# A change to a kernel

A Trainium2 kernel in Tile for eight cores. Each change is traced through the code before it is run; then its result is given, and at the end why.

## The inputs

From the reference program:

~~~python
kernel_name = 'mk_adj_preln_d4_adj_r2_cc2d4e'
~~~

The reference program's inputs, by name, type and shape, before any split over the cores:

~~~text
x: bfloat16 [8, 1024, 128]
adj: bfloat16 [8, 1024, 1024]
L0_gnn_eps: bfloat16 [1]
L0_gnn_W1: bfloat16 [128, 256]
L0_gnn_b1: bfloat16 [256]
L0_gnn_W2: bfloat16 [256, 128]
L0_gnn_b2: bfloat16 [128]
L1_gnn_W: bfloat16 [128, 128]
L1_gnn_b: bfloat16 [128]
L2_gnn_W_q: bfloat16 [128, 128]
L2_gnn_W_k: bfloat16 [128, 128]
L2_gnn_W_v: bfloat16 [128, 128]
L2_gnn_W_e: bfloat16 [8, 1]
L2_gnn_W_o: bfloat16 [128, 128]
L3_gnn_W: bfloat16 [4, 128, 128]
L3_gnn_w1: bfloat16 [4, 128]
L3_gnn_b1: bfloat16 [4]
L3_gnn_w2: bfloat16 [4, 128]
L3_gnn_b2: bfloat16 [4]
L3_gnn_alpha: bfloat16 [4]
L3_gnn_bias: bfloat16 [4, 128]
~~~

## The kernel

This version passes the check below. Lines that stand in the diff are not repeated here, as marked.

~~~python
import concourse.bass as bass
import concourse.tile as tile
from concourse import mybir
from concourse.masks import make_identity
from concourse.kernels.custom_comms.mesh import tile_mesh_allgather_device
F32 = mybir.dt.float32
BF = mybir.dt.bfloat16
ALU = mybir.AluOpType
ACT = mybir.ActivationFunctionType
AX = mybir.AxisListType
P = 128
NT = 8
N = 1024
D = 128
HW = 512
def input_shard_spec():
    core = ("core_a", "core_b", "hbm")
    return {"x": (core, None, None), "adj": (core, None, None)}
def kernel(tc, ins, outs):
    nc = tc.nc
    out = outs[0]
    from contextlib import ExitStack
    with ExitStack() as st:
        cp = st.enter_context(tc.tile_pool(name="const", bufs=1))
        wk = st.enter_context(tc.tile_pool(name="work", bufs=2))
        sm = st.enter_context(tc.tile_pool(name="small", bufs=4))
        ps = st.enter_context(tc.tile_pool(name="psum", bufs=1, space=bass.MemoryType.PSUM))
        ET_ = mybir.EngineType
        yb, every = body(tc, nc, ins, out, cp, wk, sm, ps, lambda: tc.manual_schedule(engines={ET_.PE, ET_.Activation, ET_.DVE}))
        gather(tc, nc, out, yb, every)
def body(tc, nc, ins, out, cp, wk, sm, ps, manual):
    V, S, G, T = nc.vector, nc.scalar, nc.gpsimd, nc.tensor
    def big(dt=F32, shape=None):
        return ps.tile(shape or [P, 1024], dt, name="S", tag="S", bufs=3)
    def small(dt=F32, shape=None, tag=None):
        return ps.tile(shape or [P, 512], dt, name="A", tag="A", bufs=2)
    idb = cp.tile([P, P], BF, name="idb")
    make_identity(nc, idb[:])
    ones = cp.tile([P, P], BF, name="ones")
    G.memset(ones[:], 1.0)
    epsc = cp.tile([P, 1], F32, name="epsc")
    V.memset(epsc[:], 1e-5)
    wrm = cp.tile([P, HW], BF, name="wrm")
    V.memset(wrm[:], 0.001)
    S.preload_act_table_set("natural_log_exp_and_others")
    xb = cp.tile([P, NT, D], BF, name="xb", tag="xb")
    xin = ins["x"][0].rearrange("(a p b) d -> p a b d", a=2, p=P, b=4)
    adj = ins["adj"][0].rearrange("(a p b) m -> a b p m", a=2, p=P, b=4)
    adjN = cp.tile([P, NT, N], BF, name="adjN", tag="adjN")
    W1 = cp.tile([P, 256], BF, name="W1")
    W2 = cp.tile([P, 2, D], BF, name="W2")
    L1W = cp.tile([P, D], BF, name="L1W")
    Wqkvo = cp.tile([P, 4, D], BF, name="Wqkvo")
    W3 = cp.tile([P, 4, D], BF, name="W3")
    sv = cp.tile([P, 23], BF, name="sv")
    b2 = cp.tile([P, D], BF, name="b2")
    l1b = cp.tile([P, D], BF, name="l1b")
    biasb = cp.tile([P, 512], BF, name="biasb")
    w12 = cp.tile([P, 2, 4], BF, name="w12")
    def ld(o, i):
        nc.sync.dma_start(out=o, in_=i)
    def lda(t):
        ld(adjN[:, t, :], adj[t // 4, t % 4])
    ld(xb[:].rearrange("p (a b) d -> p a b d", a=2), xin)
    lda(0)
    ld(sv[:, 0:1], ins["L0_gnn_eps"][:].partition_broadcast(P))
    lda(1)
    ld(sv[:, 1:3], ins["L0_gnn_b1"].rearrange("(k p) -> p k", p=P))
    lda(2)
    ld(b2[:], ins["L0_gnn_b2"][:].partition_broadcast(P))
    lda(3)
    ld(W1[:], ins["L0_gnn_W1"][:, :])
    lda(4)
    ld(W2[:], ins["L0_gnn_W2"].rearrange("(k p) d -> p k d", p=P))
    lda(5)
    lda(6)
    lda(7)
    ld(L1W[:], ins["L1_gnn_W"][:, :])
    for i, nm in enumerate(("q", "k", "v", "o")):
        ld(Wqkvo[:, i, :], ins["L2_gnn_W_" + nm][:, :])
    ld(l1b[:], ins["L1_gnn_b"][:].partition_broadcast(P))
    ld(sv[:, 3:11], ins["L2_gnn_W_e"].rearrange("h o -> (h o)").partition_broadcast(P))
    ld(sv[:, 11:15], ins["L3_gnn_alpha"][:].partition_broadcast(P))
    ld(sv[:, 15:19], ins["L3_gnn_b1"][:].partition_broadcast(P))
    ld(sv[:, 19:23], ins["L3_gnn_b2"][:].partition_broadcast(P))
    ld(W3[:], ins["L3_gnn_W"].rearrange("h f o -> f h o"))
    ld(w12[:, 0, :], ins["L3_gnn_w1"].rearrange("h o -> o h"))
# ... lines 88 to 103 stand in the diff
        rs = sm.tile([P, NT], F32, name="rs")
        S.activation(rs[:, :nt], lnv[:, :nt], ACT.Exp, scale=-0.5)
        return rs
    def ln_nm(mv, rs, t0, nt, extra=None):
        if extra is not None:
            V.tensor_tensor(rs[:, :nt], rs[:, :nt], extra[:, t0:t0 + nt], op=ALU.mult)
        nm = sm.tile([P, NT], F32, name="nm")
        V.scalar_tensor_tensor(nm[:, :nt], mv[:, :nt, 0], -1.0, rs[:, :nt], op0=ALU.mult, op1=ALU.mult)
        return nm
    def ln_apply(dst, src, t0, nt, rs, nm, nact=2):
        ys = []
        for k in range(nt):
            t = t0 + k
            if k < nact:
                S.activation(dst[:, t, 0:D], src[:, t, :], ACT.Relu, bias=nm[:, k:k + 1], scale=rs[:, k:k + 1])
            else:
                y = sm.tile([P, D], F32, name="lny")
                V.tensor_scalar(y[:], src[:, t, :], rs[:, k:k + 1], nm[:, k:k + 1], op0=ALU.mult, op1=ALU.add)
                ys.append((t, y))
        for t, y in ys:
            V.tensor_scalar(dst[:, t, 0:D], y[:], 0.0, None, op0=ALU.max)
    h0 = cp.tile([P, NT, D], BF, name="h0", tag="hA")
    adjT = cp.tile([P, NT, N], BF, name="adjT")
    svf = cp.tile([P, 23], F32, name="svf")
    eps1, we, al = svf[:, 0:1], svf[:, 3:11], svf[:, 11:15]
    b1 = svf[:, 1:3]
    epsI = cp.tile([P, P], BF, name="epsI")
    weI = cp.tile([P, 8, P], BF, name="weI")
    wT = cp.tile([P, 5, D], BF, name="wT")
    o1 = cp.tile([P, 2, N], BF, name="o1", tag="zp")
    h1 = cp.tile([P, NT, D], BF, name="h1")
    h0T = cp.tile([P, N], BF, name="h0T", tag="h0T")
    deg = cp.tile([P, NT], F32, name="deg")
    dpos = cp.tile([P, NT], F32, name="dpos")
    dinv = cp.tile([P, NT], F32, name="dinv")
    amax = cp.tile([P, NT], BF, name="amax")
    G.tensor_copy(out=svf[:, 0:3], in_=sv[:, 0:3])
    G.tensor_tensor(xs[:], xb[:], b2[:].unsqueeze(1).to_broadcast([P, NT, D]), op=ALU.add)
    def colblk(a, t, b):
        return a[:, t, :].rearrange("p (a q b) -> p a b q", a=2, q=P, b=4)[:, b // 4, b % 4, :]
    def Tst(t):
        pt = small(BF, [P, NT, P])
        for b in range(NT):
            T.transpose(pt[:, b, :], colblk(adjN, t, b), idb[:])
        return pt
    def Tev(t, pt):
        if t % 2 == 0:
            S.copy(out=adjT[:, :, t * P:(t + 1) * P], in_=pt[:])
        else:
            V.tensor_copy(out=adjT[:, :, t * P:(t + 1) * P], in_=pt[:])
    pag = big()
    pdb = big(F32, [P, 2, 512])
    pcc = big(F32, [P, NT, D])
    def Ast(c):
        c0 = c * 256
        pa = pag[:, c0:c0 + 256]
        for m in range(NT):
            T.matmul(pa, lhsT=h0[:, m, :], rhs=adjT[:, m, c0:c0 + 256], start=(m == 0), stop=(m == NT - 1))
            if m < 2:
                T.matmul(pag[:, c0 + m * P:c0 + (m + 1) * P], lhsT=h0[:, 2 * c + m, :], rhs=epsI[:], start=False, stop=False, skip_group_check=True)
    def Aev(c):
        c0 = c * 256
        S.copy(out=h0T[:, c0:c0 + 256], in_=pag[:, c0:c0 + 256])
    def Dmm(c):
        for t in (2 * c, 2 * c + 1):
            for m in range(NT):
                T.matmul(pdb[:, 0, t:t + 1], lhsT=adjT[:, m, t * P:(t + 1) * P], rhs=ones[:, 0:1], start=(m == 0), stop=(m == NT - 1))
    def Dst():
        V.tensor_scalar(deg[:], pdb[:, 0, 0:NT], 1.0, None, op0=ALU.add)
        V.tensor_scalar(dpos[:], deg[:], 0.0, None, op0=ALU.is_gt)
        V.tensor_scalar(dinv[:], deg[:], 1e-18, None, op0=ALU.max)
        S.activation(dinv[:], dinv[:], ACT.Ln)
        S.activation(dinv[:], dinv[:], ACT.Exp, scale=-0.5)
    def Dfin():
        V.tensor_tensor(dinv[:], dinv[:], dpos[:], op=ALU.mult)
    def Bst(c):
        c0 = c * 256
        pa = pdb[:, 1, :].rearrange("p (k n) -> p k n", k=2)
        for k in range(2):
            T.matmul(pa[:, k, :], lhsT=W1[:, k * P:(k + 1) * P], rhs=h0T[:, c0:c0 + 256], start=True, stop=True)
        S.activation(o1[:, 0, c0:c0 + 256], pa[:, 0, :], ACT.Relu, bias=b1[:, 0:1])
        V.tensor_scalar(o1[:, 1, c0:c0 + 256], pa[:, 1, :], b1[:, 1:2], 0.0, op0=ALU.add, op1=ALU.max)
    def Cst(c):
        cs = slice(2 * c, 2 * c + 2)
        for t in (2 * c, 2 * c + 1):
            for k in range(2):
                T.matmul(pcc[:, t, :], lhsT=o1[:, k, t * P:(t + 1) * P], rhs=W2[:, k, :], start=(k == 0), stop=(k == 1))
        V.tensor_tensor(xs[:, cs, :], xs[:, cs, :], pcc[:, cs, :], op=ALU.add)
    def Mx(t):
        m1 = wk.tile([P, 512], BF, name="m1")
        V.tensor_tensor(m1[:], adjN[:, t, 0:512], adjN[:, t, 512:1024], op=ALU.max)
        m2 = wk.tile([P, 256], BF, name="m2")
        V.tensor_tensor(m2[:], m1[:, 0:256], m1[:, 256:512], op=ALU.max)
        V.reduce_max(amax[:, t:t + 1], m2[:], axis=AX.X)
    qkw = cp.tile([P, 2, 2, 4, 32], BF, name="qkw")
    G.memset(qkw[:], 0.0)
    wTr = wT[:].rearrange("p w (g h d) -> p w g h d", g=2, h=4)
    a1T = cp.tile([P, N], BF, name="a1T", tag="aggT")
    h2 = cp.tile([P, NT, D], BF, name="h2", tag="hA")
    h2T = cp.tile([P, N], BF, name="h2T")
    qk = cp.tile([P, 2, 2, N], BF, name="qk", tag="qk")
    vx = cp.tile([P, NT, 8, 17], BF, name="vx")
    maskT = cp.tile([P, NT, N], BF, name="maskT")
    def mask(j):
        V.tensor_scalar(maskT[:, j, :], adjT[:, j, :], 0.0, None, op0=ALU.not_equal)
    def warm(n, ps_):
        for _ in range(n):
            T.matmul(ps_, lhsT=wrm[:, 0:P], rhs=wrm[:], start=True, stop=True)
    def early():
        warm(8, pdb[:, 1, :])
        p0 = Tst(0)
        p1 = Tst(1)
        m0 = ln_bn(xb, 0, 4)
        s0 = ln_rs(m0, 4)
        m1 = ln_bn(xb, 4, 4)
        n0 = ln_nm(m0, s0, 0, 4)
        ln_apply(h0, xb, 0, 4, s0, n0)
        s1 = ln_rs(m1, 4)
        warm(2, pdb[:, 1, :])
        Tev(0, p0)
        n1 = ln_nm(m1, s1, 4, 4)
        Tev(1, p1)
        ln_apply(h0, xb, 4, 4, s1, n1)
        p2 = Tst(2)
        p3 = Tst(3)
        V.scalar_tensor_tensor(epsI[:], idb[:], eps1, idb[:], op0=ALU.mult, op1=ALU.add)
        Tev(2, p2)
        Tev(3, p3)
        Ast(0)
        p4 = Tst(4)
        Aev(0)
        p5 = Tst(5)
        Tev(4, p4)
        Tev(5, p5)
        Bst(0)
        Ast(1)
        p6 = Tst(6)
        Aev(1)
        Cst(0)
        p7 = Tst(7)
# ... lines 244 to 277 stand in the diff
                T.matmul(pa1[:, nh * HW:(nh + 1) * HW], lhsT=h1[:, m, :], rhs=adjT[:, m, nh * HW:(nh + 1) * HW], start=(m == 0), stop=(m == NT - 1))
            if m < 7:
                T.matmul(pa1[:, m * P:(m + 1) * P], lhsT=h1[:, m, :], rhs=idb[:], start=False, stop=False, skip_group_check=True)
            if m == 6:
# ... lines 282 to 287 stand in the diff
            agg1(m)
        V.tensor_scalar(qkw[:, 0, :, :, 0:16], wTr[:, 0], 0.25, None, op0=ALU.mult)
        V.tensor_copy(out=qkw[:, 1, :, :, 0:16], in_=wTr[:, 1])
        for j in range(5):
            mask(j)
        Mx(0)
        V.tensor_copy(out=a1T[:, 0:HW], in_=pa1[:, 0:HW])
        S.copy(out=a1T[:, HW:N], in_=pa1[:, HW:N])
        pl1 = big(F32, [P, NT, D])
        def W1st(hf):
            for t in range(hf * 4, hf * 4 + 4):
                T.matmul(pl1[:, t, :], lhsT=a1T[:, t * P:(t + 1) * P], rhs=wT[:, 4, :], start=True, stop=True)
        def l1t(hf, a, b, tmp=None):
            t0 = hf * 4
            if tmp is None:
                tmp = wk.tile([P, 4, D], F32, name="l1tmp", bufs=1)
            for t in range(t0 + a, t0 + b):
                V.scalar_tensor_tensor(tmp[:, t - t0, :], pl1[:, t, :], dinv[:, t:t + 1], l1b[:], op0=ALU.mult, op1=ALU.add)
            return tmp
        def l1x(hf, tmp):
# ... lines 308 to 315 stand in the diff
        warm(12, pdb[:, 1, :])
        t1_ = l1t(1, 0, 2)
        nA = ln_nm(mA, sA, 0, 4)
        ln_apply(h2, xs, 0, 4, sA, nA, 2)
        l1t(1, 2, 4, t1_)
        transpose_rows(h2T, h2, 0, 4)
        l1x(1, t1_)
        mB = ln_bn(xs, 4, 4)
        qkst(0, 0)
        sB = ln_rs(mB, 4)
        vst(0)
        nB = ln_nm(mB, sB, 4, 4)
        ln_apply(h2, xs, 4, 4, sB, nB, 2)
    G.tensor_copy(out=svf[:, 3:23], in_=sv[:, 3:23])
    for h in range(8):
        G.tensor_scalar(weI[:, h, :], idb[:], we[:, h:h + 1], None, op0=ALU.mult)
    G.memset(vx[:, :, :, 16:17], 1.0)
    def transpose_rows(dst, src, t0, nt, act=False):
        pt = small(BF, [P, NT, P])
        for t in range(t0, t0 + nt):
            T.transpose(pt[:, t - t0, :], src[:, t, 0:D], idb[:])
        (S.copy if act else V.tensor_copy)(out=dst[:, t0 * P:(t0 + nt) * P], in_=pt[:, :nt, :].rearrange("p a b -> p (a b)"))
    def qkst(hf, g):
        sl = slice(hf * HW, (hf + 1) * HW)
        pa = big(F32, [P, 2, 512])
        for w in range(2):
            T.matmul(pa[:, w, :], lhsT=qkw[:, w, g].rearrange("p h d -> p (h d)"), rhs=h2T[:, sl], start=True, stop=True)
        if g == 0:
            V.tensor_copy(out=qk[:, g, 0, sl], in_=pa[:, 0])
            S.copy(out=qk[:, g, 1, sl], in_=pa[:, 1])
        else:
            S.copy(out=qk[:, g, :, sl], in_=pa[:])
    def vst(hf):
        pa = small(F32, [P, 4, 8, 16])
        for q in range(4):
            t = hf * 4 + q
            T.matmul(pa[:, q].rearrange("p h d -> p (h d)"), lhsT=h2T[:, t * P:(t + 1) * P], rhs=wT[:, 2, :], start=True, stop=True)
        V.tensor_copy(out=vx[:, hf * 4:hf * 4 + 4, :, 0:16], in_=pa[:])
    amd = cp.tile([P, NT, P], BF, name="amd", tag="zm")
    amB = cp.tile([P, N], BF, name="amB", tag="h0T")
    dfT = cp.tile([P, NT, N], BF, name="dfT", tag="adjN")
    MT = cp.tile([P, NT, N], BF, name="MT")
    ET = cp.tile([P, NT, N], BF, name="ET")
    W3T = cp.tile([P, 4, D], BF, name="W3T")
    ww1 = cp.tile([P, 4, P], BF, name="ww1")
    ww1f = cp.tile([P, 4], F32, name="ww1f")
    ww2 = cp.tile([P, 4], BF, name="ww2")
    w3s = cp.tile([P, 4, D], BF, name="w3s")
    w3a = cp.tile([P, 4, D], BF, name="w3a")
    oma = cp.tile([P, 4], F32, name="oma")
    i4 = cp.tile([P, 4, P], BF, name="i4")
    G.tensor_copy(out=i4[:], in_=idb[:].unsqueeze(1).to_broadcast([P, 4, P]))
    row0 = cp.tile([P, P], BF, name="row0")
    G.memset(row0[:], 0.0)
    G.memset(row0[0:1, :], 1.0)
    qI = cp.tile([P, P], BF, name="qI")
    bsum = cp.tile([P, 4], F32, name="bsum")
    h3 = cp.tile([P, NT, D + 1], BF, name="h3")
    G.memset(h3[:, :, D:D + 1], 1.0)
    h3T = cp.tile([P, N], BF, name="h3T")
    fts = cp.tile([P, NT, 4, D + 1], BF, name="fts")
    rB = cp.tile([P, 4, N], BF, name="rB")
    tj = cp.tile([P, NT, 4], F32, name="tj")
    vj = cp.tile([P, NT, 4], F32, name="vj")
    def w3prep1():
        pw = small(BF, [P, NT, P])
        for h in range(4):
            T.transpose(pw[:, h, :], W3[:, h, :], idb[:])
        V.tensor_copy(out=W3T[:], in_=pw[:, 0:4, :])
    def w3prep2():
        pf = small(F32, [P, 2, 4])
        for w in range(2):
            for h in range(4):
                T.matmul(pf[:, w, h:h + 1], lhsT=W3T[:, h, :], rhs=w12[:, w, h:h + 1], start=True, stop=True)
        V.tensor_copy(out=ww1f[:], in_=pf[:, 0, :])
        V.tensor_copy(out=ww2[:], in_=pf[:, 1, :])
        G.tensor_copy(out=ww1[:], in_=ww1f[:].unsqueeze(2).to_broadcast([P, 4, P]))
    def w3prep3():
        V.tensor_scalar(oma[:], al, -1.0, 1.0, op0=ALU.mult, op1=ALU.add)
        for h in range(4):
            V.tensor_scalar(w3s[:, h, :], W3[:, h, :], oma[:, h:h + 1], None, op0=ALU.mult)
    def w3prep4():
        for h in range(4):
            V.tensor_scalar(w3a[:, h, :], W3[:, h, :], al[:, h:h + 1], None, op0=ALU.mult)
        V.tensor_scalar(qI[:], idb[:], 0.25, None, op0=ALU.mult)
        V.tensor_tensor(bsum[:], svf[:, 15:19], svf[:, 19:23], op=ALU.add)
    def amx1():
        G.tensor_copy(out=amd[:], in_=amax[:].unsqueeze(2).to_broadcast([P, NT, P]))
    def amx2(hf):
        pm = small()
        for t in range(4):
            T.matmul(pm[:, t * P:(t + 1) * P], lhsT=amd[:, hf * 4 + t, :], rhs=idb[:], start=True, stop=True)
        V.tensor_copy(out=amB[:, hf * HW:(hf + 1) * HW], in_=pm[:])
    def dft(j):
        G.tensor_tensor(dfT[:, j, :], adjT[:, j, :], amB[:], op=ALU.subtract)
    def mtq(j):
        S.activation(MT[:, j, 0:HW], dfT[:, j, 0:HW], ACT.Exp, scale=1e9)
    fill = {}
    def at(step, f):
        fill.setdefault(step, []).append(f)
    at(0, lambda: transpose_rows(h2T, h2, 4, 4, act=True))
    at(1, lambda: qkst(1, 0))
    at(1, lambda: vst(1))
    at(1, lambda: mask(5))
    at(2, lambda: (mask(6), mask(7)))
    at(3, lambda: qkst(0, 1))
    at(5, lambda: qkst(1, 1))
    for i, st_ in enumerate((4, 6, 7, 9, 10, 12, 13)):
        at(st_, lambda t=1 + i: Mx(t))
    at(5, w3prep1)
    at(8, w3prep2)
    at(8, w3prep3)
    at(11, w3prep4)
    at(14, amx1)
    at(16, lambda: amx2(0))
    at(17, lambda: (amx2(1), [dft(j) for j in range(NT)]))
    for j in range(4):
        at(24 + j, lambda j=j: mtq(j))
    for i in range(5):
        at(27 + i, lambda i=i: prework(i // 2, i % 2, True))
# ... lines 436 to 496 stand in the diff
        epi = None
        cur = {}
        def flush_av():
            ih, g, j, ws = pends.pop(0)
# ... lines 501 to 518 stand in the diff
            for g in range(2):
                for j in range(NT):
                    prs = [big(F32, [P, 2, 512]) for _ in range(2)]
                    for hh in range(4):
                        T.matmul(prs[hh // 2][:, hh % 2, :], lhsT=weI[:, g * 4 + hh, :], rhs=adjT[:, j, isl], start=True, stop=False)
# ... lines 524 to 534 stand in the diff
                        S.activation(e[:], prs[pr][:], ACT.Exp)
                        w = wk.tile([P, 2, 512], BF, name="w", tag="w", bufs=6)
# ... lines 537 to 565 stand in the diff
        off = [0, 129, 512, 641]
        for j in range(NT):
# ... lines 568 to 658 stand in the diff
def gather(tc, nc, out, yb, every):
    qs = [nc.scalar, nc.sync]
    tile_mesh_allgather_device(tc, every[:], yb[:].rearrange("p t d -> p (t d)"), "R P F -> S P R F", replica_groups=[list(range(8))])
    ov = out.rearrange("r (a p b) d -> r p a (b d)", a=2, p=P, b=4)
    for r in range(8):
        qs[r % 2].dma_start(out=ov[r], in_=every[:, r, :].rearrange("p (a f) -> p a f", a=2))
~~~

## The check

Each version is built for the chip and then run in the instruction-level simulator with its race detector on. The run must end, and the outputs must be finite and agree with the reference within bounds. A version can fail by a data race, a semaphore race, a deadlock, NaN or inf, wrong values, a read of memory that it has not written, or a refusal by the build. The simulator fills memory that was never written with NaN and refuses most reads of bytes that still belong to an earlier tile. Tile gives a tile its slot at its first write; tiles of one tag take their slots in the order in which the code first writes them, while other ready work may be reordered; a deadlock over slots is found when the kernel is built.

## Change 1, to the kernel above

~~~diff
--- before.py
+++ after.py
@@ -88,16 +88,20 @@
     ld(w12[:, 1, :], ins["L3_gnn_w2"].rearrange("h o -> o h"))
     ld(biasb[:], ins["L3_gnn_bias"].rearrange("h o -> (h o)").partition_broadcast(P))
     xs = cp.tile([P, NT, D], F32, name="xs")
-    def ln_bn(src, t0, nt):
-        mv = sm.tile([P, NT, 2], F32, name="mv")
+    def ln_bn1(src, t0, nt):
         bss = []
         for t in range(t0, t0 + nt):
-            bs = sm.tile([P, 6], F32, name="bs", bufs=5)
+            bs = sm.tile([P, 6], F32, name="bs", bufs=9)
             V.bn_stats(out=bs[:], in_=src[:, t, :])
             bss.append(bs)
-        for k in range(nt):
+        return bss
+    def ln_ag(bss):
+        mv = sm.tile([P, NT, 2], F32, name="mv")
+        for k in range(len(bss)):
             V.bn_aggr(out=mv[:, k, :], in_=bss[k][:])
         return mv
+    def ln_bn(src, t0, nt):
+        return ln_ag(ln_bn1(src, t0, nt))
     def ln_rs(mv, nt):
         lnv = sm.tile([P, NT], F32, name="lnv")
         S.activation(lnv[:, :nt], mv[:, :nt, 1], ACT.Ln, bias=epsc[:])
@@ -244,34 +248,37 @@
         Tev(6, p6)
         Tev(7, p7)
         Bst(1)
+        bA = ln_bn1(xs, 0, 2)
         Ast(2)
-        Dmm(0)
         Aev(2)
         Cst(1)
+        Dmm(0)
+        Bst(2)
+        bA += ln_bn1(xs, 2, 2)
+        Ast(3)
+        Aev(3)
         Dmm(1)
-        Bst(2)
-        Ast(3)
+        Cst(2)
+        Bst(3)
         Dmm(2)
-        mA = ln_bn(xs, 0, 4)
-        Aev(3)
         Dmm(3)
-        Cst(2)
+        bB = ln_bn1(xs, 4, 2)
         Dst()
-        Bst(3)
+        mA = ln_ag(bA)
         sA = ln_rs(mA, 4)
-        warm(4, pdb[:, 1, :])
+        Dfin()
+        Cst(3)
+        nA = ln_nm(mA, sA, 0, 4, dinv)
         pw = small(BF, [P, NT, P])
         T.transpose(pw[:, 4, :], L1W[:], idb[:])
         for i in range(4):
             T.transpose(pw[:, i, :], Wqkvo[:, i, :], idb[:])
-        Dfin()
-        Cst(3)
-        warm(6, pdb[:, 1, :])
-        nA = ln_nm(mA, sA, 0, 4, dinv)
+        warm(3, pdb[:, 1, :])
         ln_apply(h1, xs, 0, 4, sA, nA, 3)
-        mB = ln_bn(xs, 4, 4)
+        bB += ln_bn1(xs, 6, 2)
+        mB = ln_ag(bB)
+        sB = ln_rs(mB, 4)
         S.copy(out=wT[:], in_=pw[:, 0:5, :])
-        sB = ln_rs(mB, 4)
         pa1 = big()
         def agg1(m):
             for nh in range(2):
@@ -282,6 +289,7 @@
                 T.matmul(pa1[:, 7 * P:8 * P], lhsT=h1[:, 7, :], rhs=idb[:], start=False, stop=False, skip_group_check=True)
         for m in range(4):
             agg1(m)
+        warm(4, pdb[:, 1, :])
         nB = ln_nm(mB, sB, 4, 4, dinv)
         ln_apply(h1, xs, 4, 4, sB, nB)
         for m in range(4, NT):
@@ -308,8 +316,8 @@
             hs = slice(hf * 4, hf * 4 + 4)
             V.scalar_tensor_tensor(xs[:, hs, :], tmp[:], 0.0, xs[:, hs, :], op0=ALU.max, op1=ALU.add)
         W1st(0)
+        t0_ = l1t(0, 0, 4)
         W1st(1)
-        t0_ = l1t(0, 0, 4)
         l1x(0, t0_)
         mA = ln_bn(xs, 0, 4)
         sA = ln_rs(mA, 4)
@@ -436,61 +444,97 @@
     def epilogue(ih, att):
         t0 = ih * 4
         last = ih == 1
-        pt = small(BF, [P, 4, P])
+        ts = slice(t0, t0 + 4)
+        cs = slice(t0 * P, (t0 + 4) * P)
+        pt = small(BF, [P, NT, P])
         for q in range(4):
             T.transpose(pt[:, q, :], att[:, q, :], idb[:])
-        aT = wk.tile([P, 4, P], BF, name="aT")
-        V.tensor_copy(out=aT[:], in_=pt[:])
+        yield
+        aT = wk.tile([P, 4, P], BF, name="aT", bufs=1)
+        V.tensor_copy(out=aT[:], in_=pt[:, 0:4, :])
         yield
         po = small(F32, [P, 4, D])
         for q in range(4):
             T.matmul(po[:, q, :], lhsT=aT[:, q, :], rhs=wT[:, 3, :], start=True, stop=True)
-        V.tensor_tensor(xs[:, t0:t0 + 4, :], xs[:, t0:t0 + 4, :], po[:], op=ALU.add)
+        yield
+        V.tensor_tensor(xs[:, ts, :], xs[:, ts, :], po[:], op=ALU.add)
         yield
         mv = ln_bn(xs, t0, 4)
         yield
         rs = ln_rs(mv, 4)
+        yield
         nm = ln_nm(mv, rs, t0, 4)
         ln_apply(h3, xs, t0, 4, rs, nm, 2 if last else 0)
-        yield
-        transpose_rows(h3T, h3, t0, 4)
-        G.tensor_scalar(xs[:, t0:t0 + 4, :], xs[:, t0:t0 + 4, :], -1.0, None, op0=ALU.add)
+        G.tensor_scalar(xs[:, ts, :], xs[:, ts, :], -1.0, None, op0=ALU.add)
+        yield
+        yield
+        pt = small(BF, [P, NT, P])
+        for q in range(4):
+            T.transpose(pt[:, q, :], h3[:, t0 + q, 0:D], idb[:])
+        yield
+        V.tensor_copy(out=h3T[:, cs], in_=pt[:, 0:4, :].rearrange("p a b -> p (a b)"))
         yield
         pf2 = small(F32, [P, 4, 4])
         for q in range(4):
-            t = t0 + q
-            T.matmul(pf2[:, q, :], lhsT=h3T[:, t * P:(t + 1) * P], rhs=ww2[:], start=True, stop=True)
-        S.activation(vj[:, t0:t0 + 4, :], pf2[:], ACT.Exp, scale=0.2)
+            T.matmul(pf2[:, q, :], lhsT=h3T[:, (t0 + q) * P:(t0 + q + 1) * P], rhs=ww2[:], start=True, stop=True)
+        if last:
+            prb = [big(F32, [P, 2, 512]) for _ in range(2)]
+            for h in range(4):
+                T.matmul(prb[h // 2][:, h % 2, :], lhsT=ww1[:, h, :], rhs=h3T[:, cs], start=True, stop=True)
+        yield
+        S.activation(vj[:, ts, :], pf2[:], ACT.Exp, scale=0.2)
         f2b = sm.tile([P, 4, 4], F32, name="f2b")
         V.tensor_tensor(f2b[:], pf2[:], bsum[:].unsqueeze(1).to_broadcast([P, 4, 4]), op=ALU.add)
-        S.activation(tj[:, t0:t0 + 4, :], f2b[:], ACT.Exp, scale=0.8)
-        V.tensor_copy(out=fts[:, t0:t0 + 4, :, D:D + 1], in_=vj[:, t0:t0 + 4, :].unsqueeze(3))
-        yield
+        S.activation(tj[:, ts, :], f2b[:], ACT.Exp, scale=0.8)
+        V.tensor_copy(out=fts[:, ts, :, D:D + 1], in_=vj[:, ts, :].unsqueeze(3))
+        yield
+        if last:
+            pfb = [big(F32, [P, 2, 512])]
         for h in range(4):
-            pp = small(F32, [P, 512])
-            T.matmul(pp[:], lhsT=ww1[:, h, :], rhs=h3T[:, t0 * P:(t0 + 4) * P], start=True, stop=True)
-            S.activation(rB[:, h, t0 * P:(t0 + 4) * P], pp[:], ACT.Exp, scale=0.8)
-            if h % 2:
+            if not last:
+                pp = small(F32, [P, 512])
+                T.matmul(pp[:], lhsT=ww1[:, h, :], rhs=h3T[:, cs], start=True, stop=True)
                 yield
-        for t in range(t0, t0 + 4):
-            pp = small(F32, [P, 4, D])
-            pf_ = pp[:].rearrange("p h d -> p (h d)")
-            T.matmul(pf_, lhsT=h3T[:, t * P:(t + 1) * P], rhs=w3a[:].rearrange("p h d -> p (h d)"), start=True, stop=False)
-            T.matmul(pf_, lhsT=row0[:], rhs=biasb[:], start=False, stop=True)
-            V.tensor_tensor(fts[:, t, :, 0:D], pp[:], vj[:, t, :].unsqueeze(2).to_broadcast([P, 4, D]), op=ALU.mult)
-            if t % 2:
+                S.activation(rB[:, h, cs], pp[:], ACT.Exp, scale=0.8)
                 yield
-    def unit_dve(ih, h, jp, name, tag, bufs, pool=False):
+        for q in range(4):
+            t = t0 + q
+            if last:
+                if q == 2:
+                    yield
+                    S.activation(rB[:, 0:2, cs], prb[0][:], ACT.Exp, scale=0.8)
+                    S.activation(rB[:, 2:4, cs], prb[1][:], ACT.Exp, scale=0.8)
+                    yield
+                    pfb.append(big(F32, [P, 2, 512]))
+                pp = pfb[q // 2][:, q % 2, :]
+            else:
+                pt_ = small(F32, [P, 512])
+                pp = pt_[:]
+            T.matmul(pp, lhsT=h3T[:, t * P:(t + 1) * P], rhs=w3a[:].rearrange("p h d -> p (h d)"), start=True, stop=False)
+            T.matmul(pp, lhsT=row0[:], rhs=biasb[:], start=False, stop=True)
+            if not last:
+                yield
+                V.tensor_tensor(fts[:, t, :, 0:D], pp.rearrange("p (h d) -> p h d", h=4), vj[:, t, :].unsqueeze(2).to_broadcast([P, 4, D]), op=ALU.mult)
+                yield
+        if last:
+            yield
+            for q in range(4):
+                V.tensor_tensor(fts[:, t0 + q, :, 0:D], pfb[q // 2][:, q % 2, :].rearrange("p (h d) -> p h d", h=4), vj[:, t0 + q, :].unsqueeze(2).to_broadcast([P, 4, D]), op=ALU.mult)
+            yield
+    def unit_u(ih, h, jp):
         isl = slice(ih * HW, (ih + 1) * HW)
         u = wk.tile([P, 2, 512], BF, name="u", tag="e", bufs=4)
         for k in range(2):
             V.tensor_scalar(u[:, k, :], rB[:, h, isl], tj[:, jp * 2 + k, h:h + 1], 1.0, op0=ALU.mult, op1=ALU.max)
+        return u
+    def unit_w(ih, jp, u, name, tag, bufs, pool=False):
+        isl = slice(ih * HW, (ih + 1) * HW)
         w = wk.tile([P, 2, 512], BF, name=name, tag=tag, bufs=bufs)
         (G if pool else V).tensor_tensor(w[:], u[:], MT[:, jp * 2:jp * 2 + 2, isl], op=ALU.mult)
         return w
     pre = {}
     def prework(h, jp, pool=False):
-        pre[h, jp] = unit_dve(0, h, jp, "wa", "wa", 8, pool)
+        pre[h, jp] = unit_w(0, jp, unit_u(0, h, jp), "wa", "wa", 8, pool)
     with manual():
         early()
         pends = []
@@ -501,18 +545,16 @@
             if j == 0:
                 cur["pA"] = small(F32, [P, 4, 4, 17])
                 if g == 0:
-                    cur["att"] = wk.tile([P, 4, D], BF, name="att")
+                    cur["att"] = wk.tile([P, 4, D], BF, name="att", bufs=1)
             pA, att = cur["pA"], cur["att"]
             for hh in range(4):
                 for it in range(4):
                     T.matmul(pA[:, it, hh, :], lhsT=ws[hh // 2][:, hh % 2, it * P:(it + 1) * P], rhs=vx[:, j, g * 4 + hh, :], start=(j == 0 and hh == 0 and it == 0), stop=(j == NT - 1), skip_group_check=True)
-            if j == NT - 1:
-                rc = sm.tile([P, 4, 4, 1], F32, name="rc")
-                V.reciprocal(rc[:], pA[:, :, :, 16:17])
-                V.tensor_tensor(att[:, :, g * 64:(g + 1) * 64].rearrange("p a (h d) -> p a h d", h=4), pA[:, :, :, 0:16], rc[:].to_broadcast([P, 4, 4, 16]), op=ALU.mult)
-                if g == 1:
-                    return epilogue(ih, att)
-            return None
+            return (ih, g, pA, att) if j == NT - 1 else None
+        def normalise(ih, g, pA, att):
+            rc = sm.tile([P, 4, 4, 1], F32, name="rc")
+            V.reciprocal(rc[:], pA[:, :, :, 16:17])
+            V.tensor_tensor(att[:, :, g * 64:(g + 1) * 64].rearrange("p a (h d) -> p a h d", h=4), pA[:, :, :, 0:16], rc[:].to_broadcast([P, 4, 4, 16]), op=ALU.mult)
         step = 0
         for ih in range(2):
             isl = slice(ih * HW, (ih + 1) * HW)
@@ -524,11 +566,9 @@
                     for hh in range(4):
                         r = 32 * hh
                         T.matmul(prs[hh // 2][:, hh % 2, :], lhsT=qk[r:r + 32, g, 1, j * P:(j + 1) * P], rhs=qk[r:r + 32, g, 0, isl], start=False, stop=True, tile_position=(r, 0))
-                    ne = None
-                    if len(pends) == 2:
-                        ne = flush_av()
-                        if ne is not None:
-                            epi = ne
+                    done = flush_av() if len(pends) == 2 else None
+                    if epi is not None:
+                        next(epi, None)
                     ws = []
                     for pr in range(2):
                         e = wk.tile([P, 2, 512], BF, name="e", tag="e", bufs=4)
@@ -537,29 +577,57 @@
                         V.tensor_tensor(w[:], e[:], maskT[:, j, isl].unsqueeze(1).to_broadcast([P, 2, 512]), op=ALU.mult)
                         ws.append(w)
                     pends.append((ih, g, j, ws))
-                    if epi is not None and ne is None and next(epi, 1) == 1:
+                    if epi is not None and next(epi, 1) == 1:
                         epi = None
+                    if done:
+                        normalise(*done)
+                        if done[1] == 1:
+                            epi = epilogue(done[0], done[3])
+                            cur["skip"] = True
                     for f in fill.get(step, []):
                         f()
+                    if cur.pop("skip", False):
+                        pass
                     step += 1
+                    if done and done[1] == 1:
+                        first = epi
+                        def lead(gen):
+                            yield
+                            yield from gen
+                        epi = lead(first)
         flush_av()
-        epi = flush_av()
-        n = 0
-        jm = 0
+        for _ in epi or ():
+            pass
+        normalise(*flush_av())
+        epi = epilogue(1, cur["att"])
+        def mt(j):
+            sl_ = slice(0, N) if j >= 4 else slice(HW, N)
+            S.activation(MT[:, j, sl_], dfT[:, j, sl_], ACT.Exp, scale=1e9)
         todo = [(h, jp) for h in range(4) for jp in range(2)][5:]
+        next(epi)
+        for j in range(6):
+            mt(j)
+        next(epi)
+        next(epi)
+        u0 = unit_u(0, *todo[0])
+        next(epi)
+        next(epi)
+        next(epi)
+        mt(6)
+        pre[todo[0]] = unit_w(0, todo[0][1], u0, "wa", "wa", 8)
+        next(epi)
+        next(epi)
+        next(epi)
+        u1 = unit_u(0, *todo[1])
+        next(epi)
+        next(epi)
+        mt(7)
+        pre[todo[1]] = unit_w(0, todo[1][1], u1, "wa", "wa", 8)
+        next(epi)
+        u2 = unit_u(0, *todo[2])
+        pre[todo[2]] = unit_w(0, todo[2][1], u2, "wa", "wa", 8)
         for _ in epi:
-            n += 1
-            if todo and n >= 1:
-                prework(*todo.pop(0))
-            if jm < NT and n not in (3, 5, 6):
-                sl_ = slice(0, N) if jm >= 4 else slice(HW, N)
-                S.activation(MT[:, jm, sl_], dfT[:, jm, sl_], ACT.Exp, scale=1e9)
-                jm += 1
-        for jm in range(jm, NT):
-            sl_ = slice(0, N) if jm >= 4 else slice(HW, N)
-            S.activation(MT[:, jm, sl_], dfT[:, jm, sl_], ACT.Exp, scale=1e9)
-        for q_ in todo:
-            prework(*q_)
+            pass
         base = cp.tile([P, NT, 4, D], BF, name="base", tag="qk")
         GT = cp.tile([P, N], BF, name="GT", tag="aggT")
         yb = cp.tile([P, NT, D], BF, name="yb", tag="xb")
@@ -568,91 +636,125 @@
             S.activation(ET[:, j, :], dfT[:, j, :], ACT.Exp)
         def view4(pz):
             return pz[:].rearrange("p (b f) -> p b f", b=2)[:, :, 0:258].rearrange("p b (q f) -> p b q f", q=2)
-        def gstage(ih):
+        gs = {}
+        def g1(ih):
             pg = big()
+            gs["pg", ih] = pg
             for j in range(NT):
                 for q in range(4):
                     t = ih * 4 + q
                     T.matmul(pg[:, off[q]:off[q] + 129], lhsT=ET[:, j, t * P:(t + 1) * P], rhs=h3[:, j, :], start=(j == 0 and q in (0, 2)), stop=(j == NT - 1), skip_group_check=True)
+        def g2(ih):
+            pg = gs["pg", ih]
             rg = sm.tile([P, 2, 2, 1], F32, name="rg")
             V.reciprocal(rg[:], view4(pg)[:, :, :, 128:129])
             gn = wk.tile([P, 4, D], BF, name="gn", bufs=1)
             V.tensor_tensor(gn[:].rearrange("p (b q) d -> p b q d", b=2), view4(pg)[:, :, :, 0:128], rg[:].to_broadcast([P, 2, 2, 128]), op=ALU.mult)
+            gs["gn", ih] = gn
+        def g3(ih):
             pt = small(BF, [P, NT, P])
             for q in range(4):
-                T.transpose(pt[:, q, :], gn[:, q, :], idb[:])
+                T.transpose(pt[:, q, :], gs["gn", ih][:, q, :], idb[:])
             S.copy(out=GT[:, ih * HW:(ih + 1) * HW], in_=pt[:, 0:4, :].rearrange("p a b -> p (a b)"))
-            for q in range(4):
-                t = ih * 4 + q
-                pb = small()
-                T.matmul(pb[:], lhsT=GT[:, t * P:(t + 1) * P], rhs=w3s[:].rearrange("p h d -> p (h d)"), start=True, stop=False)
-                T.matmul(pb[:], lhsT=h3T[:, t * P:(t + 1) * P], rhs=i4[:].rearrange("p h d -> p (h d)"), start=False, stop=True)
-                S.copy(out=base[:, t].rearrange("p h d -> p (h d)"), in_=pb[:])
+        def g4(ih, q):
+            t = ih * 4 + q
+            pb = small()
+            T.matmul(pb[:], lhsT=GT[:, t * P:(t + 1) * P], rhs=w3s[:].rearrange("p h d -> p (h d)"), start=True, stop=False)
+            T.matmul(pb[:], lhsT=h3T[:, t * P:(t + 1) * P], rhs=i4[:].rearrange("p h d -> p (h d)"), start=False, stop=True)
+            S.copy(out=base[:, t].rearrange("p h d -> p (h d)"), in_=pb[:])
         zps = {}
-        def fin1(ih, h, pz):
+        def fin1(ih, h):
+            pz = zps["pz", ih, h]
             sc = sm.tile([P, 2, 2, 1], F32, name="sc")
             V.reciprocal(sc[:], view4(pz)[:, :, :, 128:129])
-            zs = wk.tile([P, 4, D], BF, name="zs")
+            zs = wk.tile([P, 4, D], BF, name="zs", bufs=3)
             for q in range(4):
                 S.activation(zs[:, q, :], pz[:, off[q]:off[q] + 128], ACT.Copy, scale=sc[:, q // 2, q % 2, :])
-            zps["zs", h] = zs
-        def fin2(ih, h, pz):
+            zps["zs", ih, h] = zs
+        def fin2(ih, h):
             z = wk.tile([P, 4, D], BF, name="z")
-            V.tensor_tensor(z[:], zps["zs", h][:], base[:, ih * 4:ih * 4 + 4, h, :], op=ALU.add)
+            V.tensor_tensor(z[:], zps["zs", ih, h][:], base[:, ih * 4:ih * 4 + 4, h, :], op=ALU.add)
             ez = wk.tile([P, 4, D], BF, name="ez")
             S.activation(ez[:], z[:], ACT.Exp)
-            zps["z", h], zps["ez", h] = z, ez
-        def fin3(ih, h, pz):
+            zps["z", ih, h], zps["ez", ih, h] = z, ez
+        def fin3(ih, h):
             if h == 0:
                 zps["p"] = cp.tile([P, 4, 4, D], BF, name="zp", tag="zp", bufs=1)
                 zps["m"] = cp.tile([P, 4, 4, D], BF, name="zm", tag="zm", bufs=1)
                 zps["y"] = small()
             zp, zm, py = zps["p"], zps["m"], zps["y"]
-            V.tensor_scalar(zp[:, h], zps["z", h][:], 0.0, None, op0=ALU.max)
-            V.tensor_scalar(zm[:, h], zps["ez", h][:], 1.0, None, op0=ALU.min)
+            V.tensor_scalar(zp[:, h], zps["z", ih, h][:], 0.0, None, op0=ALU.max)
+            V.tensor_scalar(zm[:, h], zps["ez", ih, h][:], 1.0, None, op0=ALU.min)
             T.matmul(py[:], lhsT=qI[:], rhs=zp[:, h].rearrange("p q d -> p (q d)"), start=(h == 0), stop=False)
             T.matmul(py[:], lhsT=qI[:], rhs=zm[:, h].rearrange("p q d -> p (q d)"), start=False, stop=(h == 3))
             if h == 3:
                 V.tensor_tensor(yb[:, ih * 4:ih * 4 + 4, :], xs[:, ih * 4:ih * 4 + 4, :], py[:].rearrange("p (q d) -> p q d", q=4), op=ALU.add)
-        def mains(pz, h, jp, w, first, last):
-            for k in range(2):
-                j = jp * 2 + k
-                for q in range(4):
-                    T.matmul(pz[:, off[q]:off[q] + 129], lhsT=w[:, k, q * P:(q + 1) * P], rhs=fts[:, j, h, :], start=(first and k == 0 and q in (0, 2)), stop=(last and k == 1), skip_group_check=True)
-        evs = {}
-        lastp = [0]
-        pos = [0]
-        def tick():
-            for f in evs.pop(pos[0], []):
+        def mains(ih, h, seq):
+            pz = big()
+            zps["pz", ih, h] = pz
+            for n_, jp in enumerate(seq):
+                w = W[ih, h, jp]
+                for k in range(2):
+                    j = jp * 2 + k
+                    for q in range(4):
+                        T.matmul(pz[:, off[q]:off[q] + 129], lhsT=w[:, k, q * P:(q + 1) * P], rhs=fts[:, j, h, :], start=(n_ == 0 and k == 0 and q in (0, 2)), stop=(n_ == 3 and k == 1), skip_group_check=True)
+        W = {(0, h, jp): pre[h, jp] for h in range(4) for jp in range(2)}
+        U0 = [(0, 1, 2, 1), (0, 0, 2, 0), (0, 0, 3, 0), (0, 1, 3, 0), (0, 3, 2, 1), (0, 2, 2, 0), (0, 2, 3, 0), (0, 3, 3, 0)]
+        U1 = [(0, 0, 1), (0, 1, 0), (1, 0, 1), (0, 2, 0), (0, 3, 0), (1, 1, 0), (2, 0, 1), (1, 2, 0), (1, 3, 0), (2, 1, 0), (3, 0, 1), (2, 2, 0), (2, 3, 0), (3, 1, 0), (3, 2, 0), (3, 3, 0)]
+        units = U0 + [(1,) + u_ for u_ in U1]
+        ev = {}
+        def at3(pos, f, *a_):
+            ev.setdefault(pos, []).append(lambda: f(*a_))
+        at3(3, mains, 0, 0, (0, 1, 2, 3))
+        at3(3, g1, 0)
+        at3(4, fin1, 0, 0)
+        at3(4, mains, 0, 1, (0, 1, 3, 2))
+        at3(5, g2, 0)
+        at3(6, fin1, 0, 1)
+        at3(6, g3, 0)
+        at3(7, mains, 0, 2, (0, 1, 2, 3))
+        at3(7, g4, 0, 0)
+        at3(7, g4, 0, 1)
+        at3(8, g4, 0, 2)
+        at3(8, g4, 0, 3)
+        at3(8, fin1, 0, 2)
+        at3(8, mains, 0, 3, (0, 1, 3, 2))
+        at3(9, fin2, 0, 0)
+        at3(9, g1, 1)
+        at3(10, fin1, 0, 3)
+        at3(10, fin3, 0, 0)
+        at3(10, fin2, 0, 1)
+        at3(11, g2, 1)
+        at3(11, fin3, 0, 1)
+        at3(11, fin2, 0, 2)
+        at3(12, fin3, 0, 2)
+        at3(12, g3, 1)
+        at3(12, fin2, 0, 3)
+        at3(13, fin3, 0, 3)
+        at3(13, g4, 1, 0)
+        at3(13, g4, 1, 1)
+        at3(14, g4, 1, 2)
+        at3(14, g4, 1, 3)
+        for h, p_ in ((0, 13), (1, 17), (2, 21), (3, 24)):
+            at3(p_, mains, 1, h, (1, 2, 3, 0))
+            at3(p_ + 1, fin1, 1, h)
+            at3(p_ + 2, fin2, 1, h)
+            at3(p_ + 3, fin3, 1, h)
+        pu = None
+        n = 0
+        while n < len(units) or pu is not None or ev:
+            if n < len(units):
+                u_ = units[n]
+                nu = (u_, unit_u(*u_[:3]))
+            else:
+                nu = None
+            if pu is not None:
+                (ih, h, jp, pool), u = pu
+                W[ih, h, jp] = unit_w(ih, jp, u, "w3", "w", 6, bool(pool))
+            pu = nu
+            for f in ev.pop(n, []):
                 f()
-            pos[0] += 1
-        for ih in range(2):
-            for h in range(4):
-                order = [2, 3] if ih == 0 else [0, 1, 2, 3]
-                ws = {jp: pre[h, jp] for jp in range(2)} if ih == 0 else {}
-                usepool = order[0] if h < 3 else None
-                for jp in order:
-                    ws[jp] = unit_dve(ih, h, jp, "w3", "w", 6, pool=(jp == usepool))
-                    tick()
-                pz = big()
-                seq = [jp for jp in range(4) if jp != usepool]
-                if usepool is not None:
-                    seq.append(usepool)
-                for n_, jp in enumerate(seq):
-                    mains(pz, h, jp, ws[jp], n_ == 0, n_ == 3)
-                if ih == 0 and h == 1:
-                    gstage(0)
-                p = max(pos[0], lastp[0] + 1)
-                if ih == 0 and h < 2:
-                    p = 4 + h
-                lastp[0] = p
-                args = (ih, h, pz)
-                for k_, f in enumerate((fin1, fin2, fin3)):
-                    evs.setdefault(p + k_ + 1, []).append(lambda f=f, args=args: f(*args))
-                if ih == 0 and h == 3:
-                    evs.setdefault(p + 3, []).append(lambda: gstage(1))
-        while evs:
-            tick()
+            n += 1
     qs = [nc.scalar, nc.sync]
     every = cp.tile([P, 8, NT * D], BF, name="every", tag="adjN")
     return yb, every
~~~

### Trace

1. Hunks in order.
   - Statistics: `ln_bn` splits into `ln_bn1` and `ln_ag`; tag `bs` goes from 5 to 9 buffers.
   - `early`: `Dmm`, `Cst`, `Bst` and the statistics of `xs` are re-ordered; the `warm` counts on `pdb[:, 1, :]` change; `sB` moves before the `wT` copy; `l1t(0, 0, 4)` moves between the two `W1st`.
   - `epilogue`: many more yields. The last one uses `prb` and `pfb` (PSUM tag `S`, 3 slots); `aT` drops to 1 buffer; `unit_dve` becomes `unit_u` plus `unit_w`.
   - Attention loop: `att` drops to 1 buffer, `normalise` moves after the mask products, `epi` advances twice a step.
   - Tail: explicit `next(epi)` calls and `mt`.
   - Last stage: `gstage` becomes `g1` to `g4`, `zs` gets 3 buffers, a position table `ev` drives everything, and units are reordered over tag `w` (6 slots).

2. Statistics before their data? `ln_bn1(xs, 0, 2)` follows the earlier `Cst(0)`, which adds into `xs[:, 0:2]`; `(xs, 2, 2)` follows `Cst(1)`, `(xs, 4, 2)` follows `Cst(2)`, `(xs, 6, 2)` follows `Cst(3)`. Live `bs` tiles: 4 from `bA` plus 2 from `bB` before `ln_ag(bA)`, so 6 of 9. Every read finds finished rows.

3. Degrees: all four `Dmm` precede `Dst()`, `Dfin()` follows it, and `ln_nm(mA, sA, 0, 4, dinv)` follows `Dfin()`. `Dmm` writes bank 0 of `pdb`, while `Bst` and `warm` write bank 1. `start=True` clears written-bits only in its own 2 KiB bank, as the Trainium skill's PSUM page says, so neither disturbs the other. Each `Dmm` column is a closed group before the next one starts.

4. `Ast(2)` and `Ast(3)` share bank 1 of `pag`. `Ast(3)`'s start clears bits for columns of `Ast(2)`, whose sums are complete and are only read by `Aev(2)`. The `warm(4, ...)` between `agg1(3)` and `agg1(4)` happens while the groups of `pa1` are open, but it writes `pdb`, another tile and other banks. The open sums survive.

5. `l1t(0, 0, 4)` reads rows 0 to 3 of `pl1`, exactly 4·128·4 = 2048 bytes, one bank; `W1st(1)` writes the next bank. `W1st(0)` stands before the read.

6. Does tag `A` (2 slots) jam in the attention loop? `flush_av` runs two steps late. At step 17 it completes (0,1,7); `normalise` reads `pA`, then `epi` is made and wrapped in `lead`. Step 18 writes the new `pA` on the slot freed by `normalise`, already ahead in code order; the first `next` eats `lead`'s yield, the second does the transposes into `pt`. Step 19: `aT` copy, then `po`. Step 20: `xs` add, `ln_bn`. Each later PSUM tile is read out one segment before the next is made.
   At step 25 the flush of (1,0,7) is followed by the rB exponential of head 0, the head 1 `pp`, then `normalise`; at step 26 the new `pA` takes the old `pA` slot while that `pp` holds the other. No wait points forward.

7. `att` with one buffer: the second `att` is first written by `normalise` at step 25; the first is last read by the transposes of step 18. `aT` is likewise read by `po` in step 19, long before the second epilogue. One buffer suffices.

8. Does `prework` at steps 27 to 31 read unwritten `rB` or `tj`? Segments: `vj`/`tj` at step 24, `rB` head 0 at 25, head 1 at 26, head 2 at 27, head 3 at 28. Head 0 is used at 27 and 28, head 1 at 29 and 30, head 2 at 31. `mtq(j)` writes `MT` at 24 to 27: pair 0 is used at 27, pair 1 at 28. All are written first. The remaining segment is drained by `for _ in epi or ()`.

9. The last epilogue has 16 yields; explicit `next(epi)` calls number 1+2+3+3+2+1 = 12, so no `StopIteration`. Tag `S`: two `prb` and `pfb[0]` fill 3 slots; the two `rB` exponentials free `prb` before `pfb.append`. `todo` is (2,1), (3,0), (3,1), so `pre` gets all 8 keys and tag `wa` needs exactly its 8 slots. `mt(0)` to `mt(7)` complete `MT` before the units of the loop.

10. Are units written before `mains` names them? Iteration n writes unit n-1, then runs `ev[n]`. `mains(0,0)` at 3 needs units 1 and 2: written at 2 and 3. `mains(0,1)` at 4 needs 0 and 3: at 1 and 4. `(0,2)` at 7 needs 5, 6; `(0,3)` at 8 needs 4, 7. For ih=1: h=0 needs 8, 9, 11, 12, the last at 13; h=1 needs 10, 13, 15, 16, last at 17; h=2 needs 14, 17, 19, 20, last at 21; h=3 needs 18, 21, 22, 23, last at 24. The positions 13, 17, 21, 24 fit exactly, and `or ev` keeps the loop running to 27.

11. Tag `w`, 6 slots: does out-of-order release deadlock? At iteration 17 tiles 10, 13, 14, 15 are live and 16 is fifth; at 21, tiles 14, 17, 18, 19, 20 are five. Strict rotation would be different: unit 16 would want the slot of unit 10, held until the very `mains` that needs unit 16. Is it rotation? In the unchanged code `pa1` is the fourth `S` tile while `pdb`, the first written, is still written by `warm(12, pdb[:, 1, :])` after it; rotation would block there. Slots therefore come from whichever is free, and five of six fit.

12. Last-stage PSUM and buffers. `S`: at position 3 `pz` and `pg`; at 4 `fin1(0,0)` frees before `mains(0,1)`; never above three. `A`: `py` lives from 10 to 13 and `g3(1)` at 12 uses the other slot; `fin3(0,3)` frees `py` before `g4(1,0)` at 13. `zs`: the fourth, at 10, finds the first consumed by `fin2(0,0)` at 9. `z` and `ez` have two each and are consumed at the following position.

13. `base`: `g4(0,*)` at 7 and 8 precedes `fin2(0,0)` at 9; `g4(1,*)` at 13 and 14 precedes `fin2(1,0)` at 15. `fin3` reads `xs` after the -1 applied in the epilogue; that GpSimd op touches SBUF only and stands after the layer-norm reads. New PSUM readers are all VectorE or ScalarE, and the pool products read SBUF. Space: `zs` adds 1 KiB, `aT` and `att` give back 2 KiB, `bs` adds little.

14. Weighing: no certain fault and no unclosed read was found. The riskiest new access is the `w` slot of unit 16, written while unit 10 waits for `mains(1,1)`; the free slots left by `mains(1,0)` at 13 close it. The forecast is a pass, with residual doubt over slots and the omitted lines.

Verdict before the run: it passes the check (chance of passing: 86 in 100).

### Result

The version passed the check.

## Why change 1 passed

A near version read memory that it had not written, or went out of bounds:

~~~text
concourse.bass_interp.WorkerFailure: Worker process crashed during simulation: 1 (exit code 1), 2 (exit code 1), 3 (exit code 1), 4 (exit code 1), 5 (exit code 1), 6 (exit code 1), 7 (exit code 1), 8 (exit code 1)
Worker 1 raised RuntimeError: Attempt to read data for sbuf tensor fts_217 (id: 61) accessed memory that's partially uninitialized
(The other workers' errors are in this exception's `raised`, and on stderr.)
~~~

From that version to this one:

~~~diff
--- before.py
+++ after.py
@@ -460,14 +460,12 @@
         V.tensor_tensor(xs[:, ts, :], xs[:, ts, :], po[:], op=ALU.add)
         yield
-        yield
         mv = ln_bn(xs, t0, 4)
         yield
-        yield
         rs = ln_rs(mv, 4)
-        yield
         yield
         nm = ln_nm(mv, rs, t0, 4)
         ln_apply(h3, xs, t0, 4, rs, nm, 2 if last else 0)
         G.tensor_scalar(xs[:, ts, :], xs[:, ts, :], -1.0, None, op0=ALU.add)
+        yield
         yield
         pt = small(BF, [P, NT, P])
@@ -599,4 +597,6 @@
                         epi = lead(first)
         flush_av()
+        for _ in epi or ():
+            pass
         normalise(*flush_av())
         epi = epilogue(1, cur["att"])
@@ -604,6 +604,6 @@
             sl_ = slice(0, N) if j >= 4 else slice(HW, N)
             S.activation(MT[:, j, sl_], dfT[:, j, sl_], ACT.Exp, scale=1e9)
-        next(epi)
         todo = [(h, jp) for h in range(4) for jp in range(2)][5:]
+        next(epi)
         for j in range(6):
             mt(j)
@@ -614,15 +614,13 @@
         next(epi)
         next(epi)
+        mt(6)
         pre[todo[0]] = unit_w(0, todo[0][1], u0, "wa", "wa", 8)
         next(epi)
         next(epi)
-        mt(6)
+        next(epi)
+        u1 = unit_u(0, *todo[1])
+        next(epi)
+        next(epi)
         mt(7)
-        next(epi)
-        next(epi)
-        next(epi)
-        u1 = unit_u(0, *todo[1])
-        next(epi)
-        next(epi)
         pre[todo[1]] = unit_w(0, todo[1][1], u1, "wa", "wa", 8)
         next(epi)
~~~

The tightest place is the end of `epilogue(0)`. It is a generator, so code past its last reached `yield` is never emitted. Made at step 17 and wrapped in `lead`, it runs segment 1 at step 18 and then two segments a step, so step 31 ends with segment 27. The write of `fts[:, 3, :, 0:D]` is segment 28. Only `for _ in epi or (): pass` emits it before `epi = epilogue(1, cur["att"])` discards the generator. The rule comes from the code.

The near version lacked that drain and had two more yields on net: three extra around the layer norm, one fewer after `G.tensor_scalar`. Its loop therefore stopped after the `q == 2` matmuls. The product for row 2, and the matmuls and product for row 3, were never emitted. Column D of these rows had been written by the `vj` copy, which fits "partially uninitialized" on `fts`. The message does not name the reader; it is likely `mains(0, 0)` at `j` = 2.

With the fewer yields alone, row 3 would still be missing, so the drain decides it (not run).

On a chip. No chip run of this version is shown, and a pass in the simulator leaves that open.

The trace in hindsight. The forecast was right. Step 8 decided it with "The remaining segment is drained by `for _ in epi or ()`", which is true: segment 28 of 28 is left after step 31. It did not say that this segment writes row 3 of `fts`.

The 16 yields and 12 explicit calls, the unit positions 13, 17, 21, 24, and the slot counts recount correctly.

Step 14 named the slot of unit 16 as the riskiest access; the near run puts the risk in the drain instead. Step 11 inferred from `pa1` and `pdb` that slots are not taken in strict rotation. The clean build settles that doubt for this kernel.

To carry over. When work is moved into a generator advanced a fixed number of times, count its yields against the advances up to the point where its variable is reassigned, and list which buffer rows the unreached segments would have written.
